# A change to a kernel

A Trainium2 kernel in raw Bass. Each change is traced through the code before it is run; then its result is given, and at the end why.

## The inputs

From the reference program:

~~~python
kernel_name = 'mk_lm_tower_d1_tok_ids256_r4_9adb26'
~~~

The reference program's inputs, by name, type and shape:

~~~text
x: int32 [32, 256]
L0_tok_a_n: float32 [50257, 64]
L0_tok_b_n: float32 [50257, 64]
L0_tok_rule_transform: float32 [100, 64, 64]
L0_tok_token_rules: int32 [50257]
L0_tok_proj_w: float32 [64, 64]
L0_tok_proj_b: float32 [64]
L0_attn_w_qkv: float32 [1536, 64]
L0_attn_w_out: float32 [64, 512]
L0_attn_b_out: float32 [64]
L0_ffn_Wg: float32 [64, 8]
L0_ffn_bg: float32 [8]
L0_ffn_W1: float32 [8, 64, 128]
L0_ffn_b1: float32 [8, 128]
L0_ffn_W2: float32 [8, 128, 64]
L0_ffn_b2: float32 [8, 64]
~~~

## The kernel

This version passes the check below. Parts that the changes do not touch are left out, as marked.

~~~python
from contextlib import ExitStack
import concourse.bass as bass
from concourse import mybir
from concourse.alu_op_type import AluOpType as ALU
F32, F16, BF16 = mybir.dt.float32, mybir.dt.float16, mybir.dt.bfloat16
I32, U32 = mybir.dt.int32, mybir.dt.uint32
ACT = mybir.ActivationFunctionType
AX = mybir.AxisListType
P = 128
EPS = 1e-5
PI = 3.141592653589793
ROUND = 12582912.0
RSQRT_SEED = 1597463007.0
NEWTON = 3
FAR = -1e30
class Steps:
    def __init__(self, eng, sem, base=0):
        self.eng, self.sem, self.base, self.n = eng, sem, base, 0
    def go(self, ins):
        ins.then_inc(self.sem, 1)
        self.n += 1
    def sync(self, alone=None):
        self.eng.wait_ge(self.sem, self.base + self.n)
        if alone is not None:
            self.eng.sem_inc(alone, 1)
    def then(self, ins, alone=None):
        self.go(ins)
        self.sync(alone)
def wait_past(eng, sem, value):
    if not isinstance(value, int) or value > 0:
        eng.wait_ge(sem, value)
def program(nc, x, tables, rule_transform, token_rules, proj_w, proj_b, w_qkv, w_out, b_out,
            wg, bg, w1, b1, w2, b2, out):
    B, S = x.shape
    V, NR = token_rules.shape[0], rule_transform.shape[0]
    D = proj_w.shape[0]
    H = w_qkv.shape[0] // (3 * D)
    E, _, HID = w1.shape
    T = B * S
    TPS = S // P
    NC = T // P
    W = 32
    SLOTS = T // W + NR
    SPT = P // W
    NG = SLOTS // SPT
    assert SLOTS % SPT == 0
    NPOS = SLOTS * W
    GB = 8
    NB_FULL, NB_REST = NG // GB, NG % GB
    NBATCH = NB_FULL + (NB_REST > 0)
    QB = GB * SPT
    SPG = 2
    TG = SPG * TPS
    NGRP = B // SPG
    GT = TG * P
    RB = 8
    CPB = 5
    with ExitStack() as ctx:
        def sb(name, shape, dt):
            return ctx.enter_context(nc.sbuf_tensor(name, shape, dt))
        def sem(name):
            return ctx.enter_context(nc.semaphore(name))
        bank = [ctx.enter_context(nc.psum_tensor(f"bank{i}", [P, 512], F32)) for i in range(8)]
        by_position = nc.dram_tensor("by_position", (NPOS, D), F32).ap()
# ... lines 65 to 70 left out
        before = sb("before", [P, P], BF16)
# ... lines 72 to 84 left out
        fold = sb("fold", [P, NR * D], F32)
# ... lines 86 to 98 left out
        start_a = sb("start_a", [P, NR], BF16)
        start_b = sb("start_b", [P, NR], BF16)
        ranked = sb("ranked", [P, CPB * NR], F32)
        pos_f = sb("pos_f", [P, NC], F32)
        pos_i = sb("pos_i", [P, NC], I32)
        pos_t = sb("pos_t", [P, NC], I32)
        pos_p = sb("pos_p", [P, NC], F32)
        pos_g = sb("pos_g", [P, NC], F32)
        id_f = sb("id_f", [P, NC], F32)
        NH = 4
        is_part = sb("is_part", [P, NH, P], F32)
        is_tile = sb("is_tile", [P, NH, NG], F32)
        spos_f = sb("spos_f", [P, NG], F32)
        spos_i = sb("spos_i", [P, NG], I32)
        col_i = sb("col_i", [P, 1], I32)
        col_j = sb("col_j", [P, 1], I32)
        col_n = sb("col_n", [P, 1], BF16)
        col_end = sb("col_end", [P, 1], F32)
        past = sb("past", [P, SLOTS], BF16)
        slot_f = sb("slot_f", [1, NBATCH * QB], F32)
        slot_at = sb("slot_at", [1, NBATCH * QB], I32)
        feats = sb("feats", [P, GB, D + 1], F32)
        feats_t = sb("feats_t", [P, GB * P], F32)
        mapped = sb("mapped", [W, QB * D], F32)
        h_all = sb("h_all", [P, NC, D], F32)
        wn = sb("wn", [D, 3 * H, D], F32)
        wc = sb("wc", [D, 2 * H, D], F32)
        wo = sb("wo", [D, H * D], F32)
        wo_t = sb("wo_t", [D, H, D], F32)
        wtmp = sb("wtmp", [P, 2 * H * D], F32)
        wkv_h = sb("wkv_h", [P, 2 * H * D], F16)
        wkv_l = sb("wkv_l", [P, 2 * H * D], F16)
        p_t = sb("p_t", [P, H // 2, P], F32)
        q_w = sb("q_w", [D, H, D], F32)
        fro = sb("fro", [D, 2 * H + E], F32)
        fro_all = sb("fro_all", [P, 2 * H + E], F32)
        fro_root = sb("fro_root", [P, 2 * H + E], F32)
        scale_up = sb("scale_up", [P, 2 * H + E], F32)
        scale_dn = sb("scale_dn", [P, 2 * H + E], F32)
        inv_c2 = sb("inv_c2", [P, 2 * H], F32)
# ... lines 139 to 170 left out
        NT = TG * (2 * H + 2)
# ... lines 172 to 212 left out
        cleared = sem("cleared")
# ... lines 214 to 226 left out
        nslots_ready, ends_done, past_ready, slots_done, slots_ready = (
            sem(n) for n in ("nslots_ready", "ends_done", "past_ready", "slots_done", "slots_ready"))
        sorted_ready, pos_ready = sem("sorted_ready"), sem("pos_ready")
        angle_steps, angles_ready, trig_ready = sem("angle_steps"), sem("angles_ready"), sem("trig_ready")
        rows_in = [sem(f"rows_in{i}") for i in range(NBATCH)]
        rows_arrived = sem("rows_arrived")
        feats_steps, feats_ready, feats_turned, feats_t_ready = (
            sem(n) for n in ("feats_steps", "feats_ready", "feats_turned", "feats_t_ready"))
        slots_mapped, mapped_ready, mapped_out = (
            sem(n) for n in ("slots_mapped", "mapped_ready", "mapped_out"))
        h_in = [sem(f"h_in{i}") for i in range(NGRP)]
        h_arrived = sem("h_arrived")
        ln1_steps, kvn_steps, ln2_steps, mask_steps, m_steps, h2_steps = (
            sem(n) for n in ("ln1_steps", "kvn_steps", "ln2_steps", "mask_steps", "m_steps", "h2_steps"))
        x1_turned, x1_t_ready, rs_steps = sem("x1_turned"), sem("x1_t_ready"), sem("rs_steps")
        kv_done, sq_ready, sums_ready = sem("kv_done"), sem("sq_ready"), sem("sums_ready")
        xs_ready, g_done, g_ready = sem("xs_ready"), sem("g_done"), sem("g_ready")
        t_done, t_ready, m_done, attn_done = sem("t_done"), sem("t_ready"), sem("m_done"), sem("attn_done")
        x2_turned, x2_t_ready = sem("x2_turned"), sem("x2_t_ready")
# ... lines 246 to 249 left out
        pe_waited, dve_waited, act_waited = sem("pe_waited"), sem("dve_waited"), sem("act_waited")
        LN_STEPS = 5 + 3
        KVN_STEPS = 2 + 1
        ANGLE_STEPS = 3
        RS_STEPS = 2 + 3 * NEWTON
        MASK_STEPS = 3 + 2 * TG + 3
        M_STEPS = 5
        H2_STEPS = 2
        halves = 2 * TG
        def cols_by(c):
            return c + 1 + c // 2 + 1
        def at_work(i):
            return tuple(0 <= g < NGRP for g in (i, i - 1, i - 2, i - 3, i + 1, i + 2))
        block = ctx.enter_context(nc.Block())
        @block.sync
        def _(sp):
            sp.dma_start(ids[:, :].rearrange("p (b s) -> p b s", s=TPS),
                         x.rearrange("b (p s) -> p b s", s=TPS)).then_inc(ids_in, 16)
            sp.dma_start(fold[0:D, :].rearrange("d (r e) -> d r e", e=D),
                         rule_transform.rearrange("r d e -> d r e")).then_inc(fold_in, 16)
            sp.dma_start(pwb[:, 0:D], proj_w).then_inc(fold_in, 16)
            sp.dma_start(pwb[:, D:D + 1], proj_b.rearrange("(d o) -> d o", o=1)).then_inc(fold_in, 16)
            sp.dma_start(wn[:, :, :], w_qkv.rearrange("(g e) d -> e g d", e=D)).then_inc(qkv_in, 16)
            sp.dma_start(wo[:, :], w_out).then_inc(wo_in, 16)
            for half in range(2):
                sp.dma_start(w1f[half * D:(half + 1) * D, :, :],
                             w1.rearrange("e d h -> d e h")).then_inc(w1_in, 16)
            sp.dma_start(w2f[:, :, :], w2.rearrange("e h d -> h e d")).then_inc(w2_in, 16)
            for half in range(2):
                sp.dma_start(wgf[half * D:(half + 1) * D, :], wg).then_inc(small_in, 16)
            sp.wait_ge(cleared, 3)
            sp.dma_start(b2f[E:2 * E, :], b2).then_inc(small_in, 16)
            sp.dma_start(b1t[:, :], b1).then_inc(small_in, 16)
            sp.dma_start(bg_all[:, :], bg.partition_broadcast(P)).then_inc(small_in, 16)
            sp.dma_start(bo_all[:, :], b_out.partition_broadcast(P)).then_inc(small_in, 16)
            posv = by_position[0:NB_FULL * QB * W, :].rearrange("(k q p) d -> k p q d", p=W, q=QB)
            with sp.Fori(0, NB_FULL) as k:
                sp.wait_ge(mapped_ready, k + 1)
                sp.dma_start(posv[k], mapped[:, :].rearrange("p (q d) -> p q d", d=D)).then_inc(mapped_out, 16)
            if NB_REST:
                sp.wait_ge(mapped_ready, NBATCH)
                sp.dma_start(by_position[NB_FULL * QB * W:NPOS, :].rearrange("(q p) d -> p q d", p=W),
                             mapped[:, 0:NB_REST * SPT * D].rearrange("p (q d) -> p q d", d=D)
                             ).then_inc(mapped_out, 16)
            outv = out.rearrange("(g q) (p s) d -> g p q (s d)", q=SPG, s=TPS)
            with sp.Fori(0, NGRP) as g:
                sp.wait_ge(out_ready, g + 1)
                sp.dma_start(outv[g], outb[:, :, :].rearrange("p (q s) d -> p q (s d)", s=TPS)
                             ).then_inc(out_sent, 16)
            sp.wait_ge(out_sent, 16 * NGRP)
        @block.gpsimd
        def _(pool):
            def triangle(c, t, base):
                c.then(pool.memset(t[:, :], 0.0))
                c.then(pool.affine_select(t[:, :], t[:, :], pattern=[[-1, P]], compare_op=ALU.is_ge,
                                          fill=1.0, base=base, channel_multiplier=1))
            def identity(c, t, off, diagonal):
                n = t.shape[1]
                c.then(pool.memset(t[:, :], off))
                c.then(pool.affine_select(t[:, :], t[:, :], pattern=[[-1, n]], compare_op=ALU.not_equal,
                                          fill=diagonal, base=0, channel_multiplier=1))
            def count(c, t, first=0):
                c.then(pool.iota(t[:, :], pattern=[[1, t.shape[1]]], base=first, channel_multiplier=0,
                                 allow_small_or_imprecise_dtypes=True))
# ... lines 314 to 317 left out
            assert c.n == CONST_FIRST
            pool.wait_ge(ids_in, 16)
            for t in range(NC):
                pool.indirect_dma_start(rules_i[:, t:t + 1], None, token_rules.rearrange("(v o) -> v o", o=1),
# ... lines 322 to 338 left out
            assert c.n == CONSTS
            pool.wait_ge(pos_p_ready, 1)
            for c in range(1, NC, 2):
                if c >= NH:
                    pool.wait_ge(cols_used, c - NH + 1)
                pool.tensor_scalar(is_part[:, c % NH, :], part_iota[:, :], pos_p[:, c:c + 1], None,
                                   ALU.is_equal).then_inc(parts_ready, 1)
            pool.wait_ge(sorted_ready, 1)
            pool.wait_ge(ranks_used, RANK_BANKS)
            for k in range(NBATCH):
                for t in range(k * GB, min(k * GB + GB, NG)):
                    pool.indirect_dma_start(rows[:, t * 2 * D:(t + 1) * 2 * D], None, tables,
                                            bass.IndirectOffsetOnAxis(ap=spos_i[:, t:t + 1], axis=0)
                                            ).then_inc(rows_in[k], 16)
                if k:
                    pool.wait_ge(rows_in[k - 1], 16 * GB)
                    pool.sem_inc(rows_arrived, 1)
            pool.wait_ge(rows_in[NBATCH - 1], 16 * (NG - (NBATCH - 1) * GB))
            pool.sem_inc(rows_arrived, 1)
            pool.wait_ge(mapped_out, 16 * NBATCH)
            pool.wait_ge(pos_ready, 1)
            for g in range(NGRP):
                for t in range(g * TG, (g + 1) * TG):
                    pool.indirect_dma_start(h_all[:, t, :], None, by_position,
                                            bass.IndirectOffsetOnAxis(ap=pos_i[:, t:t + 1], axis=0)
                                            ).then_inc(h_in[g], 16)
                if g:
                    pool.wait_ge(h_in[g - 1], 16 * TG)
                    pool.sem_inc(h_arrived, 1)
            pool.wait_ge(h_in[NGRP - 1], 16 * TG)
            pool.sem_inc(h_arrived, 1)
        @block.scalar
        def _(act):
            act.wait_ge(wc_done, 1)
            act.activation(wc[:, 0:H, :], bank[4][0:D, :].rearrange("p (h d) -> p h d", d=D), ACT.Copy).then_inc(wc_ready, 1)
            act.activation(wc[:, H:2 * H, :], bank[5][0:D, :].rearrange("p (h d) -> p h d", d=D), ACT.Copy).then_inc(wc_ready, 1)
            act.wait_ge(wot_done, 1)
            act.activation(wo_t[:, :, :], bank[7][0:D, :].rearrange("p (h d) -> p h d", d=D), ACT.Copy).then_inc(wot_ready, 1)
            act.wait_ge(fro_copied, 1)
            act.activation(fro_root[:, :], fro_all[:, :], ACT.Sqrt).then_inc(root_ready, 1)
            act.wait_ge(pq_done, 1)
            for i in range(2):
                act.activation(p_t[:, :, i * D:(i + 1) * D],
                               bank[2][:, 0:H // 2 * D].rearrange("p (h d) -> p h d", d=D), ACT.Copy).then_inc(pq_ready, 1)
            act.activation(q_w[:, :, :], bank[3][0:D, :].rearrange("p (h d) -> p h d", d=D), ACT.Copy,
                           scale=1.0 / S).then_inc(pq_ready, 1)
            with act.Fori(0, FOLD_LOOPS) as k:
                for j in range(4):
                    act.wait_ge(folded_done, 4 * k + j + 1)
                    act.activation(fold[0:D + 1, bass.ds(FOLD * (4 * k + j), FOLD)], bank[j][0:D + 1, 0:FOLD],
                                   ACT.Copy).then_inc(folded, 1)
            def trigs(k, tiles):
                lo, hi = trig[:, bass.ds(k * GB, tiles), 0, :], trig[:, bass.ds(k * GB, tiles), 1, :]
                act.wait_ge(angles_ready, k + 1)
                act.sem_inc(act_waited, 1)
                act.activation(lo, hi, ACT.Abs).then_inc(trig_ready, 1)
                act.wait_ge(trig_ready, 3 * k + 1)
                act.sem_inc(act_waited, 1)
                act.activation(hi, hi, ACT.Sin, scale=2 * PI / V).then_inc(trig_ready, 1)
                act.activation(lo, lo, ACT.Sin, scale=-2 * PI / V, bias=half_pi[:, 0:1]).then_inc(trig_ready, 1)
            def batch_evac(k, tiles):
                wait_past(act, slots_mapped, 4 * k)
                for j in range(2):
                    n = min(max(tiles - 4 * j, 0), 4)
                    if n:
                        act.wait_ge(feats_turned, 2 * k + j + 1)
                        act.activation(feats_t[0:D + 1, 4 * j * P:(4 * j + n) * P], bank[4 + j][0:D + 1, 0:n * P],
                                       ACT.Copy).then_inc(feats_t_ready, 1)
                wait_past(act, mapped_out, 16 * k)
                for j in range(4):
                    n = min(max(tiles * SPT - 8 * j, 0), 8)
                    if n:
                        act.wait_ge(slots_mapped, 4 * k + j + 1)
                        ins = act.activation(mapped[:, 8 * j * D:(8 * j + n) * D], bank[j][0:W, 0:n * D], ACT.Copy)
                ins.then_inc(mapped_ready, 1)
            trigs(0, GB)
            trigs(1, GB)
            batch_evac(0, GB)
            with act.Fori(1, NB_FULL - 1) as k:
                trigs(k + 1, GB)
                batch_evac(k, GB)
            if NB_REST:
                trigs(NB_FULL, NB_REST)
            batch_evac(NB_FULL - 1, GB)
            if NB_REST:
                batch_evac(NB_FULL, NB_REST)
            def x1_evac(g, par):
                act.wait_ge(x1_turned, g + 1)
                wait_past(act, attn_done, g - 1)
                act.activation(x1_t[par][:, :], bank[1][:, :].bitcast(F16)[:, 0:GT], ACT.Copy).then_inc(x1_t_ready, 1)
            def square(g, j):
                act.wait_ge(kv_done, halves * g + j + 1)
                wait_past(act, sums_ready, halves * g + j - 3)
                act.activation(sq[:, j % 4, :], bank[j % 2][:, :], ACT.Square).then_inc(sq_ready, 1)
            def g_evac(g):
                for s in range(SPG):
                    act.wait_ge(g_done, SPG * g + s + 1)
                    act.activation(g_sb[:, s, :], bank[2 + s][0:D, :], ACT.Copy).then_inc(g_ready, 1)
            def t_evac(g, s):
                wait_past(act, m_done, g)
                act.wait_ge(t_done, SPG * g + s + 1)
                act.activation(t_sb[:, :, s, :], bank[2 + s][:, 0:H // 2 * D].rearrange("p (h d) -> p h d", d=D),
                               ACT.Copy).then_inc(t_ready, 1)
            def x2_evac(g, par):
                act.wait_ge(x2_turned, g + 1)
                wait_past(act, w1_done, E * (g - 1))
                act.activation(x2_t[par][:, :], bank[7][:, :].bitcast(F16)[:, 0:GT], ACT.Copy).then_inc(x2_t_ready, 1)
            def mask_evac(g, par):
                act.wait_ge(mask_turned, g + 1)
                wait_past(act, back_done, g - 1)
                act.activation(mask_t[par][:, :], bank[7][0:2 * E, :].bitcast(BF16)[:, 0:GT], ACT.Copy
                               ).then_inc(mask_t_ready, 1)
            def gelu(g, e):
                act.wait_ge(w1_done, E * g + e + 1)
                wait_past(act, w2_done, E * g + e - 1)
                act.activation(hid[:, e % 2, :], bank[4 + e % 2][:, :], ACT.Gelu, bias=b1t[:, e:e + 1],
                               scale=scale_dn[:, 2 * H + e:2 * H + e + 1]).then_inc(gelu_ready, 1)
            def y_evac(g):
                act.wait_ge(w2_done, E * g + E)
                wait_past(act, back_done, g)
                act.activation(y_t[:, :], bank[6][0:D, :], ACT.Copy).then_inc(y_t_ready, 1)
            def step(i, par, att, mid, ffn, end, more, _):
                def squares(*js):
                    if att:
                        for j in js:
                            square(i, j)
                def gelus(*es):
                    if ffn:
                        for e in es:
                            gelu(i - 2, e)
                squares(0, 1)
                if ffn:
                    mask_evac(i - 2, par)
                if end:
                    gelu(i - 3, 7)
                squares(2, 3)
                if mid:
                    t_evac(i - 1, 0)
                if end:
                    y_evac(i - 3)
                squares(4)
                if mid:
                    t_evac(i - 1, 1)
                squares(5, 6, 7)
                gelus(0, 1, 2, 3, 4)
                if att:
                    g_evac(i)
                if mid:
                    x2_evac(i - 1, 1 - par)
                gelus(5)
                if more:
                    x1_evac(i + 1, 1 - par)
                gelus(6)
# ... lines 492 to 500 left out
        def _(pe):
            pe.wait_ge(const_first, CONST_FIRST)
            pe.wait_ge(cleared, 4)
            pe.wait_ge(qkv_in, 16)
            for i in range(2):
# ... lines 506 to 517 left out
            pe.wait_ge(fro_ready, 1)
            pe.matmul(bank[6][:, 0:2 * H + E], ones_f[0:D, :], fro[:, :], start=True, stop=True).then_inc(fro_done, 1)
            pe.wait_ge(wc_ready, 2)
            pe.wait_ge(wot_ready, 1)
# ... lines 522 to 531 left out
            for j in range(4):
                pe.matmul(bank[j][0:D + 1, 0:FOLD], pwb[:, :], fold[0:D, FOLD * j:FOLD * (j + 1)],
                          start=True, stop=True).then_inc(folded_done, 1)
            with pe.Fori(1, FOLD_LOOPS) as k:
                for j in range(4):
                    pe.wait_ge(folded, 4 * k + j - 3)
                    pe.matmul(bank[j][0:D + 1, 0:FOLD], pwb[:, :], fold[0:D, bass.ds(FOLD * (4 * k + j), FOLD)],
                              start=True, stop=True).then_inc(folded_done, 1)
            pe.wait_ge(counts_ready, 1)
            pe.wait_ge(folded, 4 * FOLD_LOOPS)
            pe.matmul(bank[0][:, 0:NR], ones_bf[:, :], run3[:, NC, :], start=True, stop=True)
            pe.matmul(bank[1][0:NR, 0:1], run3[:, NC, :], ones_bf[:, 0:1], start=True, stop=True).then_inc(totals_done, 1)
            pe.wait_ge(const_sort, CONST_SORT)
            pe.wait_ge(nslots_ready, 1)
            pe.matmul(bank[1][0:NR, 4:5], upto[0:NR, 0:NR], col_n[0:NR, :], start=True, stop=True).then_inc(ends_done, 1)
            pe.wait_ge(past_ready, 1)
            pe.matmul(bank[1][0:1, 0:SLOTS], ones_bf[0:NR, 0:1], past[0:NR, :], start=True, stop=True).then_inc(slots_done, 1)
            pe.wait_ge(starts_ready, 1)
            for k in range(RANK_BANKS):
                if k >= 4:
                    pe.wait_ge(ranks_used, k - 3)
                for c in range(k * CPB, min(k * CPB + CPB, NC)):
                    o = bank[2 + k % 4][:, (c % CPB) * NR:(c % CPB + 1) * NR]
                    pe.matmul(o, before[:, :], has3[:, c, :], start=True, stop=False)
                    pe.matmul(o, ones_bf[:, :], run3[:, c, :], start=False, stop=False)
                    pe.matmul(o, ones_bf[:, :], start_a[:, :], start=False, stop=False)
                    ins = pe.matmul(o, ones_bf[:, :], start_b[:, :], start=False, stop=True)
                ins.then_inc(ranks_done, 1)
            for c in range(NC):
                pe.wait_ge(cols_ready, cols_by(c))
                if c % 2:
                    pe.wait_ge(parts_ready, c // 2 + 1)
                pe.matmul(bank[6][:, 0:NG], is_part[:, c % NH, :], is_tile[:, c % NH, :],
                          start=(c == 0), stop=(c == NC - 1)).then_inc(cols_used, 1)
            def batch(k, tiles):
                pe.wait_ge(feats_ready, k + 1)
                for j in range(2):
                    for t in range(4 * j, min(4 * j + 4, tiles)):
                        ins = pe.transpose(bank[4 + j][0:D + 1, (t - 4 * j) * P:(t - 4 * j + 1) * P], feats[:, t, :],
                                           eye_f[:, :])
                    if 4 * j < tiles:
                        ins.then_inc(feats_turned, 1)
                for j in range(4):
                    n = min(max(tiles * SPT - 8 * j, 0), 8)
                    if j in (0, 2) and 2 * j < tiles:
                        pe.wait_ge(feats_t_ready, 2 * k + j // 2 + 1)
                    if n:
                        _, at = nc.values_load_multi_w_load_instructions(
                            slot_at[0:1, bass.ds(QB * k + 8 * j, 8)], engines=[mybir.EngineType.PE],
                            min_val=0, max_val=(NR - 1) * D,
                            skip_runtime_bounds_check_because="the least of it and the last rule's is stored")
                    for q in range(n):
                        s = 8 * j + q
                        ins = pe.matmul(bank[j][0:W, q * D:(q + 1) * D], feats_t[:, s * W:(s + 1) * W],
                                        fold[:, bass.ds(at[q], D)], start=True, stop=True)
                    if n:
                        ins.then_inc(slots_mapped, 1)
            pe.wait_ge(slots_ready, 1)
            pe.wait_ge(sorted_ready, 1)
            pe.wait_ge(ranks_used, RANK_BANKS)
            pe.wait_ge(cleared, 8)
            batch(0, GB)
            with pe.Fori(1, NB_FULL) as k:
                pe.wait_ge(mapped_ready, k)
                batch(k, GB)
            if NB_REST:
                pe.wait_ge(mapped_ready, NB_FULL)
                batch(NB_FULL, NB_REST)
            def x1_turn(g):
                pe.wait_ge(ln1_steps, LN_STEPS * (g + 1))
                wait_past(pe, sq_ready, halves * g)
                for t in range(TG):
                    ins = pe.transpose(bank[1][:, :].bitcast(F16)[:, t * P:(t + 1) * P],
                                       x1_16[:, t, :, :].rearrange("p a d -> p (a d)"), eye_16[:, :])
                ins.then_inc(x1_turned, 1)
            def kv(g, par, j):
                if j == 0:
                    pe.wait_ge(x1_t_ready, g + 1)
                wait_past(pe, sq_ready, halves * g + j - 1)
                cols = slice(j % 2 * H * D, (j % 2 + 1) * H * D)
                lhs = x1_t[par][:, j // 2 * P:(j // 2 + 1) * P]
                pe.matmul(bank[j % 2][:, :], lhs, wkv_h[:, cols], start=True, stop=False)
                pe.matmul(bank[j % 2][:, :], lhs, wkv_l[:, cols], start=False, stop=True).then_inc(kv_done, 1)
            def gram(g, par):
                wait_past(pe, m_steps, M_STEPS * g)
# ... lines 617 to 631 left out
            def p_times(g):
                pe.wait_ge(t_ready, SPG * (g + 1))
                for h in range(H // 2):
                    ins = pe.matmul(bank[2][:, 0:SPG * D], p_t[:, h, :], t_sb[:, h, :, :].rearrange("p s d -> p (s d)"),
                                    start=(h == 0), stop=(h == H // 2 - 1))
                ins.then_inc(m_done, 1)
# ... lines 638 to 658 left out
            def mask_turn(g):
                pe.wait_ge(mask_steps, MASK_STEPS * (g + 1))
                for t in range(TG):
                    ins = pe.transpose(bank[7][0:2 * E, :].bitcast(BF16)[:, t * P:(t + 1) * P],
                                       mask[:, t, :, :].rearrange("p a e -> p (a e)"), eye_bf[:, :])
                ins.then_inc(mask_turned, 1)
            def up(g, par, e):
# ... lines 666 to 670 left out
                pe.matmul(o, w1_l[:, e, :], x2_t[par][:, :], start=False, stop=False)
                pe.matmul(o, far[:, e, :], mask_t[par][:, :], start=False, stop=True).then_inc(w1_done, 1)
            def down(g, e):
                pe.wait_ge(gelu_ready, E * g + e + 1)
                if e == 0:
                    wait_past(pe, y_t_ready, g)
                pe.matmul(bank[6][0:D, :], w2f[:, e, :], hid[:, e % 2, :], start=(e == 0), stop=(e == E - 1)
                          ).then_inc(w2_done, 1)
# ... lines 679 to 689 left out
            def step(i, par, att, mid, ffn, end, more, _):
                def kvs(*js):
                    if att:
                        for j in js:
                            kv(i, par, j)
                def expert(e):
                    if ffn:
                        up(i - 2, par, e)
                        if e:
                            down(i - 2, e - 1)
                kvs(0, 1)
                if ffn:
                    mask_turn(i - 2)
                if end:
                    up(i - 3, 1 - par, 7)
                    down(i - 3, 6)
                kvs(2, 3)
                if mid:
                    times_q(i - 1, 0)
                if end:
                    down(i - 3, 7)
                kvs(4)
                if mid:
                    times_q(i - 1, 1)
                kvs(5)
                if end:
                    back(i - 3, 1 - par, i - 1 if mid or ffn else NGRP)
                kvs(6, 7)
                if mid:
                    p_times(i - 1)
                expert(0)
                expert(1)
                if mid:
                    attend(i - 1, 1 - par)
                expert(2)
                expert(3)
                expert(4)
                if att:
                    gram(i, par)
                if mid:
                    x2_turn(i - 1)
                expert(5)
                if more:
                    x1_turn(i + 1)
                if mid:
                    gate(i - 1, 1 - par)
                expert(6)
            pe.wait_ge(const_made, CONSTS)
            pe.wait_ge(weights_ready, 1)
            pe.wait_ge(mapped_ready, NBATCH)
            x1_turn(0)
            for i in range(4):
                step(i, i % 2, *at_work(i))
            with pe.Fori(2, NGRP // 2 - 1) as k:
                step(2 * k, 0, *at_work(4))
                step(2 * k + 1, 1, *at_work(4))
            for i in range(NGRP - 2, NGRP + 3):
                step(i, i % 2, *at_work(i))
        @block.vector
        def _(dve):
            dve.memset(ones_bf[:, :], 1.0).then_inc(cleared, 1)
            dve.memset(ones_f[:, :], 1.0).then_inc(cleared, 1)
            dve.memset(b2f[:, :], 0.0).then_inc(cleared, 1)
            dve.memset(run3[:, 0, :], 0.0).then_inc(cleared, 1)
            dve.memset(zeros[:, :], 0.0).then_inc(cleared, 1)
            dve.memset(half_pi[:, :], PI / 2).then_inc(cleared, 1)
            dve.memset(feats[:, :, D:D + 1], 1.0).then_inc(cleared, 1)
            dve.memset(feats_t[D:P, :], 0.0).then_inc(cleared, 1)
            dve.memset(fold[D:P, :], 0.0).then_inc(cleared, 1)
            dve.memset(slot_at[:, :], 0).then_inc(cleared, 1)
            dve.wait_ge(cleared, 10)
            s = Steps(dve, prep_steps)
            dve.wait_ge(wc_ready, 2)
            t3 = wtmp[0:D, :].rearrange("p (g d) -> p g d", d=D)
            s.then(dve.tensor_tensor(t3, wc[:, :, :], wc[:, :, :], ALU.mult))
            s.then(dve.tensor_reduce(fro[:, 0:2 * H], t3, AX.X, ALU.add))
            dve.wait_ge(w1_in, 32)
            t3 = wtmp[0:D, :].rearrange("p (e h) -> p e h", h=HID)
            s.then(dve.tensor_tensor(t3, w1f[0:D, :, :], w1f[0:D, :, :], ALU.mult))
            dve.tensor_reduce(fro[:, 2 * H:2 * H + E], t3, AX.X, ALU.add).then_inc(fro_ready, 1)
# ... lines 770 to 778 left out
            for i in range(2):
                ins = dve.tensor_tensor(wtmp[:, i * H * D:(i + 1) * H * D].rearrange("p (h d) -> p h d", d=D),
                                        bank[i][:, :].rearrange("p (h d) -> p h d", d=D),
                                        scale_up[:, i * H:(i + 1) * H].unsqueeze(2).broadcast_to([P, H, D]), ALU.mult)
                ins.then_inc(wt_used, 1) if i else s.then(ins)
            dve.wait_ge(wt_used, 1)
            s.then(dve.tensor_copy(wkv_h[:, :], wtmp[:, :]))
# ... lines 786 to 803 left out
            for b in range(RB):
# ... lines 805 to 809 left out
                for c in range(b * n, (b + 1) * n):
                    ins = dve.tensor_tensor(run3[:, c + 1, :], run3[:, c, :], has3[:, c, :], ALU.add)
                    ins.then_inc(counts_ready, 1) if c == NC - 1 else s.then(ins)
            dve.wait_ge(totals_done, 1)
            s.then(dve.tensor_copy(tot_i[:, :], bank[0][:, 0:NR]))
# ... lines 815 to 833 left out
            s.then(dve.tensor_scalar(slot_f[:, 0:SLOTS], bank[1][0:1, 0:SLOTS], float(NR - 1), float(D),
                                     ALU.min, ALU.mult))
            dve.tensor_copy(slot_at[:, 0:SLOTS], slot_f[:, 0:SLOTS]).then_inc(slots_ready, 1)
            for k in range(RANK_BANKS):
                c0, c1 = k * CPB, min(k * CPB + CPB, NC)
# ... lines 839 to 851 left out
            for c in range(NC):
                if c >= NH:
                    dve.wait_ge(cols_used, c - NH + 1)
                if c % 2 == 0:
                    dve.tensor_scalar(is_part[:, c % NH, :], part_iota[:, :], pos_p[:, c:c + 1], None,
# ... lines 857 to 861 left out
            dve.tensor_copy(spos_i[:, :], spos_f[:, :]).then_inc(sorted_ready, 1)
            def angles(k, tiles):
                s = Steps(dve, angle_steps, ANGLE_STEPS * k)
                lo, hi = trig[:, bass.ds(k * GB, tiles), 0, :], trig[:, bass.ds(k * GB, tiles), 1, :]
                s.then(dve.tensor_tensor(lo, spos_f[:, bass.ds(k * GB, tiles)].unsqueeze(2).broadcast_to([P, tiles, D]),
                                         freq[:, :].unsqueeze(1).broadcast_to([P, tiles, D]), ALU.mult))
                s.then(dve.tensor_scalar(hi, lo, 1.0 / V, ROUND, ALU.mult, ALU.add))
                s.then(dve.tensor_scalar(hi, hi, ROUND, float(V), ALU.subtract, ALU.mult))
                assert s.n == ANGLE_STEPS
                dve.tensor_tensor(hi, lo, hi, ALU.subtract).then_inc(angles_ready, 1)
            def features(k, tiles):
                dve.wait_ge(rows_arrived, k + 1)
                dve.wait_ge(trig_ready, 3 * (k + 1))
                wait_past(dve, feats_turned, 2 * k)
                r = rows[:, bass.ds(k * GB * 2 * D, tiles * 2 * D)]
                dve.tensor_tensor(r, r, trig[:, bass.ds(k * GB, tiles), :, :].rearrange("p t a d -> p (t a d)"), ALU.mult
                                  ).then_inc(feats_steps, 1)
                dve.wait_ge(feats_steps, k + 1)
                r4 = r.rearrange("p (t a d) -> p t a d", a=2, d=D)
                dve.tensor_tensor(feats[:, 0:tiles, 0:D], r4[:, :, 0, :], r4[:, :, 1, :], ALU.add
                                  ).then_inc(feats_ready, 1)
            angles(0, GB)
            angles(1, GB)
            features(0, GB)
            with dve.Fori(1, NB_FULL - 1) as k:
                angles(k + 1, GB)
                features(k, GB)
            if NB_REST:
                angles(NB_FULL, NB_REST)
            features(NB_FULL - 1, GB)
            if NB_REST:
                features(NB_FULL, NB_REST)
            def rsqrt(i):
                s = Steps(dve, rs_steps, RS_STEPS * i)
                u, n, y, t = nt_u[:, :], nt_i[:, :], nt_y[:, :], nt_t[:, :]
                s.then(dve.tensor_scalar(n, u.bitcast(I32), 1, None, ALU.logical_shift_right))
                s.then(dve.tensor_scalar(y.bitcast(I32), n, -1.0, RSQRT_SEED, ALU.mult, ALU.add))
                for _ in range(NEWTON):
                    s.then(dve.tensor_tensor(t, y, y, ALU.mult))
                    s.then(dve.scalar_tensor_tensor(t, t, -0.5, u, ALU.mult, ALU.mult))
                    s.then(dve.scalar_tensor_tensor(y, t, 1.5, y, ALU.add, ALU.mult))
                assert s.n == RS_STEPS
# ... lines 904 to 918 left out
            def h_of(g):
                return h_all[:, bass.ds(TG * g, TG), :]
            def ln1_center(g, par):
                dve.wait_ge(h_arrived, g + 1)
                wait_past(dve, g_done, SPG * (g - 1))
                center_ops(Steps(dve, ln1_steps, LN_STEPS * g), h_of(g), 0, x1[par], NT1)
            def ln1_normal(g, par):
                wait_past(dve, x1_turned, g)
                normal_ops(Steps(dve, ln1_steps, LN_STEPS * g), x1[par], x1_16, NT1)
            def sums(g, j):
                dve.wait_ge(sq_ready, halves * g + j + 1)
                dve.tensor_reduce(ssq[:, j // 2, j % 2 * H:(j % 2 + 1) * H],
                                  sq[:, j % 4, :].rearrange("p (h d) -> p h d", d=D), AX.X, ALU.add
                                  ).then_inc(sums_ready, 1)
            def kv_norms(g):
                s = Steps(dve, kvn_steps, KVN_STEPS * g)
                dve.wait_ge(sums_ready, halves * (g + 1))
                u = nt_u[:, 0:NT1].rearrange("p (t k) -> p t k", k=2 * H)
                s.then(dve.tensor_tensor(u, ssq[:, :, :], inv_c2[:, :].unsqueeze(1).broadcast_to([P, TG, 2 * H]), ALU.mult))
                s.then(dve.tensor_scalar(nt_u[:, 0:NT1], nt_u[:, 0:NT1], EPS, None, ALU.add))
# ... lines 939 to 967 left out
            def ln2_center(g, par):
                center_ops(Steps(dve, ln2_steps, LN_STEPS * g), h2[par], 1, x2[:, :, :], NT2)
            def ln2_normal(g):
                wait_past(dve, x2_turned, g)
                normal_ops(Steps(dve, ln2_steps, LN_STEPS * g), x2[:, :, :], x2_16, NT2)
            def choose(g):
                s = Steps(dve, mask_steps, MASK_STEPS * g)
                dve.wait_ge(gate_done, g + 1)
                wait_past(dve, mask_turned, g)
                s.then(dve.tensor_tensor(score[:, :, :], bank[7][:, 0:TG * E].rearrange("p (t e) -> p t e", e=E),
                                         bg_all[:, :].unsqueeze(1).broadcast_to([P, TG, E]), ALU.add), alone=dve_waited)
                for t in range(TG):
                    s.go(dve.max(top[:, t, :], score[:, t, :]))
                s.sync(alone=dve_waited)
                for t in range(TG):
                    s.go(dve.max_index(top_at[:, t, :], top[:, t, :], score[:, t, :]))
                s.sync()
                s.then(dve.tensor_copy(top_f[:, :, :], top_at[:, :, 0:2]))
                for n, one in enumerate((is0, is1)):
                    s.go(dve.tensor_tensor(one[:, :, :], expert_iota[:, :].unsqueeze(1).broadcast_to([P, TG, E]),
                                             top_f[:, :, n:n + 1].broadcast_to([P, TG, E]), ALU.is_equal))
                s.sync()
                s.then(dve.tensor_tensor(mask[:, :, 1, :], is0[:, :, :], is1[:, :, :], ALU.add))
                s.then(dve.tensor_scalar(mask[:, :, 0, :], mask[:, :, 1, :], -1.0, 1.0, ALU.mult, ALU.add))
                assert s.n == MASK_STEPS
            def finish(g, par):
                dve.wait_ge(back_done, g + 1)
                wait_past(dve, out_sent, 16 * g)
                dve.tensor_tensor(outb[:, :, :], bank[7][:, 0:TG * D].rearrange("p (t d) -> p t d", d=D), h2[par],
                                  ALU.add).then_inc(out_ready, 1)
            def step(i, par, att, mid, ffn, end, more, more2):
                if att:
                    for j in range(5):
                        sums(i, j)
                if end:
                    finish(i - 3, 1 - par)
                if att:
                    for j in range(5, halves):
                        sums(i, j)
                    kv_norms(i)
                if mid:
                    split_m(i - 1)
                    add_attention(i - 1, 1 - par)
                    ln2_center(i - 1, 1 - par)
                if att or mid:
                    rsqrt(i + 1)
                if att:
                    scale_x(i, par)
                if mid:
                    ln2_normal(i - 1)
                if more:
                    ln1_normal(i + 1, 1 - par)
                if more2:
                    ln1_center(i + 2, par)
                if mid:
                    choose(i - 1)
            dve.memset(nt_u[:, :], 1.0).then_inc(cleared, 1)
            dve.wait_ge(cleared, 11)
            ln1_center(0, 0)
            rsqrt(0)
            ln1_normal(0, 0)
            ln1_center(1, 1)
            for i in range(4):
                step(i, i % 2, *at_work(i))
            with dve.Fori(2, NGRP // 2 - 1) as k:
                step(2 * k, 0, *at_work(4))
                step(2 * k + 1, 1, *at_work(4))
            for i in range(NGRP - 2, NGRP + 3):
                step(i, i % 2, *at_work(i))
CONST_FIRST = 2 + 2 + 1
CONST_SORT = 4 + 4
CONSTS = 2 + 2 + 1 + 2
FOLD = 400
FOLD_LOOPS = 4
RANK_BANKS = 13
def kernel(**inputs):
# ... lines 1044 to 1054 left out
    for name, a in laid.items():
        a = np.ascontiguousarray(a)
        arrays[f"in_{name}"] = a
        args.append(nc.dram_tensor(f"in_{name}", a.shape, mybir.dt.from_np(a.dtype), kind="ExternalInput").ap())
    shape = (*laid["x"].shape, laid["L0_tok_proj_w"].shape[0])
    out = nc.dram_tensor("out_0", shape, F32, kind="ExternalOutput").ap()
# ... lines 1061 to 1064 left out
~~~

## The check

Each version is built for the chip and then run in the instruction-level simulator with its race detector on. The run must end, and the outputs must be finite and agree with the reference within bounds. A version can fail by a data race, a semaphore race, a deadlock, NaN or inf, wrong values, a read of memory that it has not written, or a refusal by the build. The simulator fills memory that was never written with NaN and refuses most reads of bytes that still belong to an earlier tile.

## Change 1, to the kernel above

~~~diff
--- before.py
+++ after.py
@@ -105,8 +105,7 @@
         pos_p = sb("pos_p", [P, NC], F32)
         pos_g = sb("pos_g", [P, NC], F32)
         id_f = sb("id_f", [P, NC], F32)
-        NH = 4
-        is_part = sb("is_part", [P, NH, P], F32)
+        NH = 8
         is_tile = sb("is_tile", [P, NH, NG], F32)
         spos_f = sb("spos_f", [P, NG], F32)
         spos_i = sb("spos_i", [P, NG], I32)
@@ -118,14 +117,17 @@
         slot_f = sb("slot_f", [1, NBATCH * QB], F32)
         slot_at = sb("slot_at", [1, NBATCH * QB], I32)
         feats = sb("feats", [P, GB, D + 1], F32)
-        feats_t = sb("feats_t", [P, GB * P], F32)
-        mapped = sb("mapped", [W, QB * D], F32)
+        feats_t0 = sb("feats_t0", [P, GB * P], F32)
+        mapped_all = sb("mapped_all", [2 * W, QB * D], F32)
+        mapped = [mapped_all[p * W:(p + 1) * W, :] for p in range(2)]
         h_all = sb("h_all", [P, NC, D], F32)
         wn = sb("wn", [D, 3 * H, D], F32)
         wc = sb("wc", [D, 2 * H, D], F32)
         wo = sb("wo", [D, H * D], F32)
         wo_t = sb("wo_t", [D, H, D], F32)
         wtmp = sb("wtmp", [P, 2 * H * D], F32)
+        is_part = wtmp[:, 0:NH * P].rearrange("p (c q) -> p c q", q=P)
+        feats_t = [feats_t0, wtmp]
         wkv_h = sb("wkv_h", [P, 2 * H * D], F16)
         wkv_l = sb("wkv_l", [P, 2 * H * D], F16)
         p_t = sb("p_t", [P, H // 2, P], F32)
@@ -233,7 +235,7 @@
         feats_steps, feats_ready, feats_turned, feats_t_ready = (
             sem(n) for n in ("feats_steps", "feats_ready", "feats_turned", "feats_t_ready"))
         slots_mapped, mapped_ready, mapped_out = (
-            sem(n) for n in ("slots_mapped", "mapped_ready", "mapped_out"))
+            sem("slots_mapped"), sem("mapped_ready"), [sem(f"mapped_out{p}") for p in range(2)])
         h_in = [sem(f"h_in{i}") for i in range(NGRP)]
         h_arrived = sem("h_arrived")
         ln1_steps, kvn_steps, ln2_steps, mask_steps, m_steps, h2_steps = (
@@ -256,6 +258,10 @@
         M_STEPS = 5
         H2_STEPS = 2
         halves = 2 * TG
+        def tiles_of(k):
+            return GB if k < NB_FULL else NB_REST
+        MAPPED = sum(-(-tiles_of(k) * SPT // 8) for k in range(NBATCH))
+        FIRST_REST = 2 * (NB_FULL // 2 - 1)
         def cols_by(c):
             return c + 1 + c // 2 + 1
         def at_work(i):
@@ -283,14 +289,20 @@
             sp.dma_start(bg_all[:, :], bg.partition_broadcast(P)).then_inc(small_in, 16)
             sp.dma_start(bo_all[:, :], b_out.partition_broadcast(P)).then_inc(small_in, 16)
             posv = by_position[0:NB_FULL * QB * W, :].rearrange("(k q p) d -> k p q d", p=W, q=QB)
-            with sp.Fori(0, NB_FULL) as k:
-                sp.wait_ge(mapped_ready, k + 1)
-                sp.dma_start(posv[k], mapped[:, :].rearrange("p (q d) -> p q d", d=D)).then_inc(mapped_out, 16)
+            def store(k, par):
+                sp.wait_ge(mapped_ready, 4 * (k + 1))
+                sp.dma_start(posv[k], mapped[par].rearrange("p (q d) -> p q d", d=D)
+                             ).then_inc(mapped_out[par], 16)
+            with sp.Fori(0, NB_FULL // 2) as k:
+                store(2 * k, 0)
+                store(2 * k + 1, 1)
+            if NB_FULL % 2:
+                store(NB_FULL - 1, 0)
             if NB_REST:
-                sp.wait_ge(mapped_ready, NBATCH)
+                sp.wait_ge(mapped_ready, MAPPED)
                 sp.dma_start(by_position[NB_FULL * QB * W:NPOS, :].rearrange("(q p) d -> p q d", p=W),
-                             mapped[:, 0:NB_REST * SPT * D].rearrange("p (q d) -> p q d", d=D)
-                             ).then_inc(mapped_out, 16)
+                             mapped[NB_FULL % 2][:, 0:NB_REST * SPT * D].rearrange("p (q d) -> p q d", d=D)
+                             ).then_inc(mapped_out[NB_FULL % 2], 16)
             outv = out.rearrange("(g q) (p s) d -> g p q (s d)", q=SPG, s=TPS)
             with sp.Fori(0, NGRP) as g:
                 sp.wait_ge(out_ready, g + 1)
@@ -355,7 +367,8 @@
                     pool.sem_inc(rows_arrived, 1)
             pool.wait_ge(rows_in[NBATCH - 1], 16 * (NG - (NBATCH - 1) * GB))
             pool.sem_inc(rows_arrived, 1)
-            pool.wait_ge(mapped_out, 16 * NBATCH)
+            pool.wait_ge(mapped_out[0], 16 * ((NBATCH + 1) // 2))
+            pool.wait_ge(mapped_out[1], 16 * (NBATCH // 2))
             pool.wait_ge(pos_ready, 1)
             for g in range(NGRP):
                 for t in range(g * TG, (g + 1) * TG):
@@ -396,32 +409,43 @@
                 act.sem_inc(act_waited, 1)
                 act.activation(hi, hi, ACT.Sin, scale=2 * PI / V).then_inc(trig_ready, 1)
                 act.activation(lo, lo, ACT.Sin, scale=-2 * PI / V, bias=half_pi[:, 0:1]).then_inc(trig_ready, 1)
-            def batch_evac(k, tiles):
-                wait_past(act, slots_mapped, 4 * k)
+            def turned_evac(k, par, tiles):
+                wait_past(act, slots_mapped, 4 * (k - 1))
                 for j in range(2):
                     n = min(max(tiles - 4 * j, 0), 4)
                     if n:
                         act.wait_ge(feats_turned, 2 * k + j + 1)
-                        act.activation(feats_t[0:D + 1, 4 * j * P:(4 * j + n) * P], bank[4 + j][0:D + 1, 0:n * P],
+                        act.activation(feats_t[par][0:D + 1, 4 * j * P:(4 * j + n) * P], bank[4 + j][0:D + 1, 0:n * P],
                                        ACT.Copy).then_inc(feats_t_ready, 1)
-                wait_past(act, mapped_out, 16 * k)
-                for j in range(4):
+            def mapped_evac(half, par, tiles, js):
+                k = 2 * half + par
+                if 0 in js:
+                    wait_past(act, mapped_out[par], 16 * half)
+                for j in js:
                     n = min(max(tiles * SPT - 8 * j, 0), 8)
                     if n:
                         act.wait_ge(slots_mapped, 4 * k + j + 1)
-                        ins = act.activation(mapped[:, 8 * j * D:(8 * j + n) * D], bank[j][0:W, 0:n * D], ACT.Copy)
-                ins.then_inc(mapped_ready, 1)
+                        act.activation(mapped[par][:, 8 * j * D:(8 * j + n) * D],
+                                       bank[j][0:W, 0:n * D], ACT.Copy).then_inc(mapped_ready, 1)
+            def batch(half, par, tiles, tiles1, tiles2):
+                k = 2 * half + par
+                if tiles2:
+                    trigs(k + 2, tiles2)
+                mapped_evac(half, par, tiles, (0, 1))
+                if tiles1:
+                    turned_evac(k + 1, 1 - par, tiles1)
+                mapped_evac(half, par, tiles, (2, 3))
             trigs(0, GB)
             trigs(1, GB)
-            batch_evac(0, GB)
-            with act.Fori(1, NB_FULL - 1) as k:
-                trigs(k + 1, GB)
-                batch_evac(k, GB)
-            if NB_REST:
-                trigs(NB_FULL, NB_REST)
-            batch_evac(NB_FULL - 1, GB)
-            if NB_REST:
-                batch_evac(NB_FULL, NB_REST)
+            turned_evac(0, 0, GB)
+            for k in range(2):
+                batch(0, k, GB, GB, GB)
+            with act.Fori(1, FIRST_REST // 2) as k:
+                batch(k, 0, GB, GB, GB)
+                batch(k, 1, GB, GB, GB)
+            for k in range(FIRST_REST, NBATCH):
+                batch(k // 2, k % 2, tiles_of(k), tiles_of(k + 1) if k + 1 < NBATCH else 0,
+                      tiles_of(k + 2) if k + 2 < NBATCH else 0)
             def x1_evac(g, par):
                 act.wait_ge(x1_turned, g + 1)
                 wait_past(act, attn_done, g - 1)
@@ -563,40 +587,50 @@
                     pe.wait_ge(parts_ready, c // 2 + 1)
                 pe.matmul(bank[6][:, 0:NG], is_part[:, c % NH, :], is_tile[:, c % NH, :],
                           start=(c == 0), stop=(c == NC - 1)).then_inc(cols_used, 1)
-            def batch(k, tiles):
+            def turn(k, tiles):
                 pe.wait_ge(feats_ready, k + 1)
+                wait_past(pe, feats_t_ready, 2 * k)
                 for j in range(2):
                     for t in range(4 * j, min(4 * j + 4, tiles)):
                         ins = pe.transpose(bank[4 + j][0:D + 1, (t - 4 * j) * P:(t - 4 * j + 1) * P], feats[:, t, :],
                                            eye_f[:, :])
                     if 4 * j < tiles:
                         ins.then_inc(feats_turned, 1)
-                for j in range(4):
+            def map_slots(k, par, tiles, js):
+                for j in js:
                     n = min(max(tiles * SPT - 8 * j, 0), 8)
-                    if j in (0, 2) and 2 * j < tiles:
+                    if n == 0:
+                        continue
+                    if j in (0, 2):
                         pe.wait_ge(feats_t_ready, 2 * k + j // 2 + 1)
-                    if n:
-                        _, at = nc.values_load_multi_w_load_instructions(
-                            slot_at[0:1, bass.ds(QB * k + 8 * j, 8)], engines=[mybir.EngineType.PE],
-                            min_val=0, max_val=(NR - 1) * D,
-                            skip_runtime_bounds_check_because="the least of it and the last rule's is stored")
+                    wait_past(pe, mapped_ready, 4 * k + j - 3)
+                    _, at = nc.values_load_multi_w_load_instructions(
+                        slot_at[0:1, bass.ds(QB * k + 8 * j, 8)], engines=[mybir.EngineType.PE],
+                        min_val=0, max_val=(NR - 1) * D,
+                        skip_runtime_bounds_check_because="the least of it and the last rule's is stored")
                     for q in range(n):
                         s = 8 * j + q
-                        ins = pe.matmul(bank[j][0:W, q * D:(q + 1) * D], feats_t[:, s * W:(s + 1) * W],
-                                        fold[:, bass.ds(at[q], D)], start=True, stop=True)
-                    if n:
-                        ins.then_inc(slots_mapped, 1)
+                        ins = pe.matmul(bank[j][0:W, q * D:(q + 1) * D],
+                                        feats_t[par][:, s * W:(s + 1) * W], fold[:, bass.ds(at[q], D)],
+                                        start=True, stop=True)
+                    ins.then_inc(slots_mapped, 1)
+            def batch(k, par, tiles, tiles1):
+                map_slots(k, par, tiles, (0, 1))
+                if tiles1:
+                    turn(k + 1, tiles1)
+                map_slots(k, par, tiles, (2, 3))
             pe.wait_ge(slots_ready, 1)
             pe.wait_ge(sorted_ready, 1)
             pe.wait_ge(ranks_used, RANK_BANKS)
-            pe.wait_ge(cleared, 8)
-            batch(0, GB)
-            with pe.Fori(1, NB_FULL) as k:
-                pe.wait_ge(mapped_ready, k)
-                batch(k, GB)
-            if NB_REST:
-                pe.wait_ge(mapped_ready, NB_FULL)
-                batch(NB_FULL, NB_REST)
+            pe.wait_ge(cleared, 11)
+            turn(0, GB)
+            for k in range(2):
+                batch(k, k, GB, GB)
+            with pe.Fori(1, FIRST_REST // 2) as k:
+                batch(2 * k, 0, GB, GB)
+                batch(2 * k + 1, 1, GB, GB)
+            for k in range(FIRST_REST, NBATCH):
+                batch(k, k % 2, tiles_of(k), tiles_of(k + 1) if k + 1 < NBATCH else 0)
             def x1_turn(g):
                 pe.wait_ge(ln1_steps, LN_STEPS * (g + 1))
                 wait_past(pe, sq_ready, halves * g)
@@ -736,7 +770,7 @@
                 expert(6)
             pe.wait_ge(const_made, CONSTS)
             pe.wait_ge(weights_ready, 1)
-            pe.wait_ge(mapped_ready, NBATCH)
+            pe.wait_ge(mapped_ready, MAPPED)
             x1_turn(0)
             for i in range(4):
                 step(i, i % 2, *at_work(i))
@@ -754,7 +788,7 @@
             dve.memset(zeros[:, :], 0.0).then_inc(cleared, 1)
             dve.memset(half_pi[:, :], PI / 2).then_inc(cleared, 1)
             dve.memset(feats[:, :, D:D + 1], 1.0).then_inc(cleared, 1)
-            dve.memset(feats_t[D:P, :], 0.0).then_inc(cleared, 1)
+            dve.memset(feats_t0[D:P, :], 0.0).then_inc(cleared, 1)
             dve.memset(fold[D:P, :], 0.0).then_inc(cleared, 1)
             dve.memset(slot_at[:, :], 0).then_inc(cleared, 1)
             dve.wait_ge(cleared, 10)
@@ -880,17 +914,18 @@
                 r4 = r.rearrange("p (t a d) -> p t a d", a=2, d=D)
                 dve.tensor_tensor(feats[:, 0:tiles, 0:D], r4[:, :, 0, :], r4[:, :, 1, :], ALU.add
                                   ).then_inc(feats_ready, 1)
+            dve.memset(feats_t[1][D:P, :], 0.0).then_inc(cleared, 1)
             angles(0, GB)
             angles(1, GB)
+            angles(2, GB)
             features(0, GB)
-            with dve.Fori(1, NB_FULL - 1) as k:
-                angles(k + 1, GB)
+            with dve.Fori(1, NB_FULL - 2) as k:
+                angles(k + 2, GB)
                 features(k, GB)
-            if NB_REST:
-                angles(NB_FULL, NB_REST)
-            features(NB_FULL - 1, GB)
-            if NB_REST:
-                features(NB_FULL, NB_REST)
+            for k in range(NB_FULL - 2, NBATCH):
+                if k + 2 < NBATCH:
+                    angles(k + 2, tiles_of(k + 2))
+                features(k, tiles_of(k))
             def rsqrt(i):
                 s = Steps(dve, rs_steps, RS_STEPS * i)
                 u, n, y, t = nt_u[:, :], nt_i[:, :], nt_y[:, :], nt_t[:, :]
@@ -1022,7 +1057,7 @@
                 if mid:
                     choose(i - 1)
             dve.memset(nt_u[:, :], 1.0).then_inc(cleared, 1)
-            dve.wait_ge(cleared, 11)
+            dve.wait_ge(cleared, 12)
             ln1_center(0, 0)
             rsqrt(0)
             ln1_normal(0, 0)
~~~

### Trace

1. The diff, in its order.
   - `NH` goes from 4 to 8. The `is_part` tensor goes; `is_tile` grows.
   - `feats_t` becomes `[feats_t0, wtmp]`. `mapped` becomes two 32-partition halves of `mapped_all`. `is_part` becomes a view of `wtmp`.
   - `mapped_out` becomes two semaphores. `tiles_of`, `MAPPED` and `FIRST_REST` are new.
   - SP: stores alternate by parity.
   - Pool: waits on both `mapped_out`.
   - ACT: `batch_evac` splits into `turned_evac` and `mapped_evac`, software-pipelined over banks 0-3 and 4-5.
   - PE: `turn` and `map_slots`; `cleared` wait 8 to 11; final wait `MAPPED`.
   - DVE: memset of `feats_t0`, a new memset of `wtmp[D:P]`, angles one batch further ahead, `cleared` 11 to 12.

2. Sizes. `bank[0..1]` holding H*D = 512 and `x1` packing 2*D into P give D=64, H=8. `FOLD*4*FOLD_LOOPS` = 6400 = NR*D gives NR=100. `RANK_BANKS`=13 at CPB=5 fits NC=64. Then SLOTS=256+100=356, SPT=4, NG=89, NB_FULL=11, NB_REST=1, NBATCH=12, QB=32. `wtmp` is [128,1024] F32; NH*P=1024 and GB*P=1024 both fit exactly. Space per partition: `is_part` gives back 2048 bytes, `is_tile` adds 4*89*4=1424, and `mapped_all` has the width of the old `mapped`. The total shrinks.

3. Views. `mapped[1]` starts at partition 32. ACT reads `bank[j][0:W]` and writes partitions 32-63: 32 rows starting on a quadrant, one input. The store's dim 0 is the partition, as the Trainium skill's DMA page requires. `mapped[par][:, ...]` slices an AP, and `feats_t[1]` is a handle sliced like `feats_t0`. These are legal as printed.

4. Does `is_part` in `wtmp` overwrite live weight scratch? DVE's printed uses end in `s.then(dve.tensor_copy(wkv_h[:, :], wtmp[:, :]))` and omitted lines before the counting loop. `is_part` is written by DVE after the rank banks, and by Pool after `pos_p_ready`, whose value `pos_p` comes from the ranks, much later in DVE's stream. DVE is a strict FIFO, and each `s.then` also waits for its own instruction. Omitted lines 786 to 803 and `later` cannot be checked; no printed line reads `wtmp` after the ranks except the new ones.

5. Ring of 8. Pool at c=9 waits `cols_used` >= 2, meaning matmuls 0 and 1 are done; slot 1 was column 1's. At c=63 it waits 56, column 55. DVE at c=8 waits 1, column 0. `cols_by` does not contain NH: c=0 gives 2, c=1 gives 3, c=2 gives 5, matching one `is_tile` per column plus `is_part` for even ones. Closed.

6. The `wtmp[D:P]` memset against PE reads of `is_part`: it follows the `sorted_ready` copy of `spos_f`, the result accumulated in bank 6. The wait ahead of that read is in omitted lines 857 to 861; a bank 6 read is only valid once all 64 matmuls end, a need the old kernel had too. Pool's writes precede PE's reads through `parts_ready`.

7. Who initialises `wtmp` for PE batch 1? Rows 64-127 come from the memset, the 11th `cleared`. ACT then writes rows 0-64. PE waits `cleared` 11 before `turn(0)`, and ACT's `turned_evac(1,1)` waits `feats_turned` 3, so ACT's row 64 write follows the memset. Rows 65-127 stay zero against the zeroed `fold` rows. `cleared` counts 10, then 11, then `nt_u` 12, all DVE in order. PE's 11 cannot be met without the new memset. Closed.

8. `feats_t` reuse. `turned_evac(k)` waits `slots_mapped` 4*(k-1): k=2 waits 4, batch 0 finished; k=7 waits 24, batches 0-5; k=11 waits 40, batches 0-9. Each covers batch k-2, the last reader of that parity. Banks 4 and 5: `turn(k)` waits `feats_t_ready` 2*k, so both earlier evacuations are done. PE's write and ACT's read never meet in one bank.

9. Banks 0-3. `map_slots` waits `mapped_ready` 4*k+j-3. For k=1, j=0 that is 1, batch 0's bank 0 evacuated; k=5, j=2 gives 19 = 4*4+2+1; k=11, j=0 gives 41 = 40+0+1. For k=0 it is skipped, with `ranks_used` and `slots_ready` covering banks 0-5. The input wait 2*k+j//2+1 gives 23 for batch 11; 22 from full batches plus one is 23. Slots 0-15 use columns 0-511 and slots 16-31 the rest, so j in (0,2) is the right place.

10. Batch ranges. FIRST_REST = 2*(5-1) = 8. ACT and PE run 0 and 1, Fori k=1..3 (batches 2-7), then 8-11. `tiles2` at 9 is 1, at 10 and 11 zero; `tiles1` at 10 is 1, at 11 zero. `trigs` covers 0-11 once each. DVE angles: 0,1,2, then 3-10 in Fori(1,9), then 11; features 0, 1-8, 9-11. `angle_steps` bases stay consecutive. `trig` and `spos_f` are indexed by whole tiles, so running ahead overwrites nothing.

11. Stores. MAPPED = 11*4+1 = 45. SP waits 4, 8, ..., 40, then 44 for batch 10, then 45 from `mapped[1]`. Each parity gets six stores, 96 each; Pool waits 16*6 on both. ACT waits 16*half before writing: batch 2 waits 16, batch 7 waits 48 on parity 1, batch 11 waits 80. Can two stores on one semaphore be in flight, the hazard the DMA page of the Trainium skill warns of? Store k+2 needs `mapped_ready` for batch k+2, which ACT raises only after the full count of store k. Closed. The rest batch calls `mapped_evac` with (0,1), so its wait is kept, and (2,3) does nothing.

12. Is there a cycle? For middle k=5: PE `map(5,(0,1))` needs `turned_evac(5)` and ACT evacuations 0,1 of batch 4; ACT batch 4 runs `trigs(6)`, those evacuations, `turned_evac(5)`, then 2,3. The evacuation of (4,0) needs only `map(4,0)`. `turn(6)` needs `features(6)`, which needs `trigs(6)` (ACT batch 4) and `feats_turned` 12 (`turn(5)`). `trigs(6)` needs `angles(6)`, issued before `features(4)`. ACT's `turned_evac(6)` needs `turn(6)`, after `map(5,(0,1))`, which needs only batch 4 evacuations 0,1. PE `map(5,2)` needs evacuation 2 of batch 4, at the end of ACT batch 4. All arrows go backward. At the start, `features(0)` needs trig 3, given by `trigs(0)`. At the end, `features(11)` needs 36 = 12*3 and 22 turned. No cycle.

13. Register loads. Eight offsets are loaded on PE per call, more calls than before in the unrolled text (29 against 9). The builder's register allocation is not shown and the Trainium skill does not say. The last load reads 352-359, inside 384, with 356-359 zeroed. Semaphores rise by one.

14. Weighing: no printed line breaks. The riskiest access is ACT's and the memset's writing into `wtmp`: PE's `cleared` 11 wait and ACT's `feats_turned` wait order ACT's first write, the `slots_mapped` wait its later ones, and the memset rests on the bank 6 wait of step 6. Residual risk lies in omitted `wtmp` readers and register use. The forecast is a pass.

Verdict before the run: it passes the check (chance of passing: 83 in 100).

### Result

The version passed the check.

## Why change 1 passed

A near version failed with a semaphore race:

~~~text
SemaphoreRace: Activation (I-7885) waits for semaphore $175 mapped_out >= 16, which can be met by SP (I-84) (incremented it to 16) and also by SP (I-94) (incremented it to 32): on hardware the wait may pass after either.
~~~

From that version to this one (the hunks that bear on the fault; 2 others are left out):

~~~diff
--- before.py
+++ after.py
@@ -236,5 +236,5 @@
             sem(n) for n in ("feats_steps", "feats_ready", "feats_turned", "feats_t_ready"))
         slots_mapped, mapped_ready, mapped_out = (
-            sem(n) for n in ("slots_mapped", "mapped_ready", "mapped_out"))
+            sem("slots_mapped"), sem("mapped_ready"), [sem(f"mapped_out{p}") for p in range(2)])
         h_in = [sem(f"h_in{i}") for i in range(NGRP)]
         h_arrived = sem("h_arrived")
@@ -292,5 +292,6 @@
             def store(k, par):
                 sp.wait_ge(mapped_ready, 4 * (k + 1))
-                sp.dma_start(posv[k], mapped[par].rearrange("p (q d) -> p q d", d=D)).then_inc(mapped_out, 16)
+                sp.dma_start(posv[k], mapped[par].rearrange("p (q d) -> p q d", d=D)
+                             ).then_inc(mapped_out[par], 16)
             with sp.Fori(0, NB_FULL // 2) as k:
                 store(2 * k, 0)
@@ -302,5 +303,5 @@
                 sp.dma_start(by_position[NB_FULL * QB * W:NPOS, :].rearrange("(q p) d -> p q d", p=W),
                              mapped[NB_FULL % 2][:, 0:NB_REST * SPT * D].rearrange("p (q d) -> p q d", d=D)
-                             ).then_inc(mapped_out, 16)
+                             ).then_inc(mapped_out[NB_FULL % 2], 16)
             outv = out.rearrange("(g q) (p s) d -> g p q (s d)", q=SPG, s=TPS)
             with sp.Fori(0, NGRP) as g:
@@ -416,7 +418,8 @@
                         act.activation(feats_t[par][0:D + 1, 4 * j * P:(4 * j + n) * P], bank[4 + j][0:D + 1, 0:n * P],
                                        ACT.Copy).then_inc(feats_t_ready, 1)
-            def mapped_evac(k, par, tiles, js):
+            def mapped_evac(half, par, tiles, js):
+                k = 2 * half + par
                 if 0 in js:
-                    wait_past(act, mapped_out, 16 * (k - 1))
+                    wait_past(act, mapped_out[par], 16 * half)
                 for j in js:
                     n = min(max(tiles * SPT - 8 * j, 0), 8)
~~~

The easiest place to break is the reuse of a `mapped` half. Store 1 starts at `mapped_ready` 8, which does not wait for store 0 to finish, so two stores can be in flight.

The near version counted both on one `mapped_out`, and ACT waited `16 * (k - 1)`. Before batch 2 that is 16, the value in the message, which names two SP increments, to 16 and to 32; these are likely stores 0 and 1. The increments of store 1 from DMA engines that are ahead can help to meet the wait while store 0 still reads `mapped[0]` on another engine. The Trainium skill's DMA page gives the rule: two DMAs in flight that share a semaphore can fill the count between them, so each in-flight slot needs its own.

The passing version uses `.then_inc(mapped_out[par], 16)` and `wait_past(act, mapped_out[par], 16 * half)`. Batch 2 waits 16 on `mapped_out[0]`. Store 2, the next to raise it, needs `mapped_ready` 12, which ACT gives only after that wait. Each semaphore thus has at most one store in flight. The kernel before the change waited `16 * k` on a single buffer, with one store in flight. What the near version would do on a chip was not run.

The trace in hindsight. The forecast was right. Step 11 decided it: it asked whether two stores on one semaphore can be in flight and closed this through `mapped_ready`. Step 12 has false words: "The evacuation of (4,0) needs only `map(4,0)`" omits `mapped_out[0]` >= 32, which store 2 gives; and `map(5,(0,1))`, "which needs only batch 4 evacuations 0,1", also needs `turned_evac(5)`, as the same step says earlier. Neither creates a cycle. Steps 4 and 6 rested on left-out lines for other `wtmp` readers and the bank 6 wait, and step 13 left register allocation open; the pass settles these for the build and the simulator only.

To carry over. When one buffer written out by DMA becomes two, check whether both stores can be in flight and whether a wait on a shared completion count can be met by the wrong one; a semaphore per half, with the next store on it held behind the wait, keeps the count unambiguous.
